# Rescheduling of the preparation work inside the 32-step adjacency load loop: staircase position, the gathers of sorted XW rows, and the fp16 split of the dense staircase factors

A Trainium2 kernel in raw Bass, reviewed for correctness before it was run.

## The reference

~~~python
import numpy as np
import jax
import jax.numpy as jnp
def _softmax(x, axis=-1):
    return jax.nn.softmax(x, axis=axis)
def _gelu(x):
    return jax.nn.gelu(x, approximate=True)
def _silu(x):
    return jax.nn.silu(x)
def _sigmoid(x):
    return jax.nn.sigmoid(x)
def _layernorm(x, axis=-1, eps=1e-05):
    m = jnp.mean(x, axis=axis, keepdims=True)
    v = jnp.var(x, axis=axis, keepdims=True)
    return (x - m) / jnp.sqrt(v + eps)
def _scatter_add(tgt, idx, src, axis=0):
    return tgt.at[idx].add(src)
def _segment_sum(src, seg, n):
    return jax.ops.segment_sum(src, seg, n)
kernel_name = 'mk_adj_resnorm_d1_adj_r2_5f6a17'
def setup_inputs(seed: int=0):
    np.random.seed(seed)
    _w = jnp.asarray
    def _rec_inputs():
        import jax
        import jax.numpy as jnp
        _gk = jax.random.key(seed)
        x = -9.806e-05 + 1 * jax.random.normal(jax.random.fold_in(_gk, 1), (2048, 128), jnp.float32)
        _a = jax.random.bernoulli(jax.random.fold_in(_gk, 2), 0.00195312, (2048, 2048))
        _a = jnp.logical_or(_a, jnp.swapaxes(_a, -1, -2))
        _a = jnp.logical_or(_a, jnp.eye(2048, dtype=bool))
        _af = _a.astype(jnp.float32)
        _af = _af * jax.random.uniform(jax.random.fold_in(_gk, 3), (2048, 2048), jnp.float32, 0.05, 1)
        adj = _af
        return (x, adj)
    x, adj = _rec_inputs()
    def _L0_gnn_setup():
        import jax, jax.numpy as jnp
        import numpy as np
        N_NODE = 2048
        N_FEA_IN = 128
        N_FEA_OUT = 128
        key = jax.random.key(seed)
        k_x, k_a, k_w, k_att = jax.random.split(key, 4)
        stdv_w = 1.0 / np.sqrt(N_FEA_OUT)
        stdv_a = 1.0 / np.sqrt(2 * N_FEA_OUT)
        X = jax.random.normal(k_x, (N_NODE, N_FEA_IN), dtype=jnp.float32)
        A = jax.random.uniform(k_a, (N_NODE, N_NODE), dtype=jnp.float32)
        W = jax.random.uniform(k_w, (N_FEA_IN, N_FEA_OUT), minval=-stdv_w, maxval=stdv_w, dtype=jnp.float32)
        a = jax.random.uniform(k_att, (1, 2 * N_FEA_OUT), minval=-stdv_a, maxval=stdv_a, dtype=jnp.float32)
        return {'X': X, 'A': A, 'W': W, 'a': a}
    _L0_gnn_all = _L0_gnn_setup()
    _L0_gnn_in = {k: v for k, v in _L0_gnn_all.items() if k in ('W', 'a')}
    del _L0_gnn_all
    return {'x': x, 'adj': adj, 'L0_gnn_W': _L0_gnn_in['W'], 'L0_gnn_a': _L0_gnn_in['a']}
def reference(x, adj, L0_gnn_W, L0_gnn_a):
    import jax
    import jax.numpy as jnp
    def _L0_gnn_ref(X, A, W, a):
        import jax, jax.numpy as jnp
        import numpy as np
        N_NODE = 2048
        N_FEA_IN = 128
        N_FEA_OUT = 128
        XW = jnp.matmul(X, W)
        f = W.shape[1]
        s_col = jnp.matmul(XW, a[0, :f])
        s_row = jnp.matmul(XW, a[0, f:])
        Z1 = jax.nn.leaky_relu(s_row[:, None] + s_col[None, :], negative_slope=0.01)
        den = jnp.exp(Z1)
        num = jnp.matmul(A, den)
        att = jnp.where(num != 0, den / jnp.where(num != 0, num, 1.0), 0.0)
        H = jnp.matmul(A, jnp.matmul(att, XW))
        return H
    x = _layernorm(x + _L0_gnn_ref(x, adj, L0_gnn_W, L0_gnn_a), axis=-1)
    return x
_drawn_inputs = setup_inputs
def setup_inputs(seed=0):
    import zlib
    import numpy as np
    out = dict(_drawn_inputs(seed))
    spreads = {}
    factors = {}
    for name, (base, spread) in spreads.items():
        noise = np.random.default_rng([zlib.crc32(name.encode()), seed]).standard_normal(out[name].shape)
        drawn = base * np.exp(spread * noise) if base else spread * noise
        out[name] = jnp.asarray(drawn.astype(out[name].dtype))
    for name, factor in factors.items():
        out[name] = (out[name] * factor).astype(out[name].dtype)
    return out
~~~

## The kernel before

This version passed the check below.

~~~python
import concourse.bass as bass
from concourse import mybir
from contextlib import ExitStack
import numpy as np
P = 128
W = 512
FEAT = 128
SLOPE = 0.01
EPS = 1e-5
TINY = 1e-18
NODES = 2048
NB = NODES // P
NS = 2 * NB - 1
BATCH = tuple((s, min(s + NB // 2, NS)) for s in range(0, NS, NB // 2))
STAIR = NB + 3
LOS = 4
R = 96
DSCALE = 8 * float(np.log(2.0))
def constants():
    q = np.arange(P)
    b = (q % 32) // NB
    cols = [np.where(b == 0, 1.0, SLOPE), np.where(b == 0, q % NB, -(q % NB)), 1.0 - b, -1.0 * b]
    rows = np.concatenate([np.arange(NB) + NB - 1.0, np.arange(NS) * 1.0])
    cst = np.concatenate([np.stack(cols, 1), np.broadcast_to(rows, (P, rows.size))], 1).astype(np.float32)
    before = (q[:, None] < q[None, :]).astype(np.float32)
    ids = np.stack(np.broadcast_arrays(np.arange(NB)[None, :], q[:, None]), 2).astype(np.float32)
    return cst, before, ids
def graph_attention_layernorm(nc, xT, x, adjT, w, wT, a2, cst, before, ids, out):
    F32 = mybir.dt.float32
    F16 = mybir.dt.float16
    BF16 = mybir.dt.bfloat16
    I32 = mybir.dt.int32
    U32 = mybir.dt.uint32
    ALU = mybir.AluOpType
    ACT = mybir.ActivationFunctionType
    AX = mybir.AxisListType
    N = NODES
    NC = N // W
    NP2 = NB // 2
    H = N // 2
    NG = 3
    ctx = ExitStack()
    with ctx:
        def sb(name, shape, dt=F32):
            return ctx.enter_context(nc.sbuf_tensor(name, shape, dt))
        def sem(name):
            return ctx.enter_context(nc.semaphore(name))
        def dram(name, shape, dt=F32):
            return nc.dram_tensor(name, shape, dt, kind="Internal").ap()
        Ahi = sb("Ahi", [P, NB, N], F16)
        Alo = sb("Alo", [P, NB, N], F16)
        stage = sb("stage", [P, NG * H])
        rrow = sb("rrow", [P, N])
        crow = sb("crow", [P, N])
        D = sb("D", [P, 2, NS, P], F16)
        xws = sb("xws", [P, N])
        tmp = sb("tmp", [P, N])
        wgt = sb("wgt", [P, N], F16)
        sums = sb("sums", [P, N], F16)
        E = sb("E", [P, 2, NB, R], F16)
        rcol = sb("rcol", [P, NB])
        ccol = sb("ccol", [P, NB])
        rs = sb("rs", [P, NB])
        cs = sb("cs", [P, NB])
        rank = sb("rank", [P, 2, NB])
        ranku = sb("ranku", [P, NB], U32)
        rest = sb("rest", [P, NB])
        perm = sb("perm", [P, 2, 3, NB], U32)
        onesb = sb("onesb", [P, 1], BF16)
        rslot = sb("rslot", [P, NS])
        cstt = sb("cstt", [P, 4 + NB + NS])
        ident = sb("ident", [P, P])
        a2s = sb("a2s", [P, 2])
        xwp = sb("xwp", [P, 2, FEAT])
        ends = sb("ends", [P, 2, NB])
        sc = sb("sc", [P, 8])
        t16 = sb("t16", [P, 4, NB])
        eexp = sb("eexp", [P, 2, NB])
        steps = sb("steps", [P, 2, NS])
        lohi = sb("lohi", [P, 2, NB], I32)
        jk = sb("jk", [P, NS], I32)
        mask = sb("mask", [P, NB])
        epst = sb("epst", [P, 2])
        stats = sb("stats", [P, NB, 6])
        mv = sb("mv", [P, NB, 2])
        rstd = sb("rstd", [P, NB])
        cj = sb("cj", [P, 2])
        z16 = sb("z16", [P, P], F16)
        xTs = tmp
        wTs = stage[:, N:N + FEAT]
        ws = stage[:, N + FEAT:N + 2 * FEAT]
        wa = stage[:, N + 2 * FEAT:N + 4 * FEAT].rearrange("p (i q) -> p i q", i=2)
        vals = xws[:, 0:5 * NB].bitcast(BF16).rearrange("p (i b v) -> p i b v", i=2, v=5)
        sorted5 = xws[:, 128:128 + 10 * NB].rearrange("p (i b v) -> p i b v", i=2, v=5)
        tie = xws[:, 384:384 + 3 * P // 2].bitcast(BF16).rearrange("p (i q) -> p i q", i=3)
        tri = xws[:, 640:640 + P]
        idt = xws[:, 768:768 + 2 * NB].rearrange("p (b v) -> p b v", v=2)
        flags = [D[:, :, :, :].rearrange("p a s j -> p (a s j)")[:, i * N:(i + 1) * N].bitcast(BF16) for i in range(3)]
        ramp16 = wgt
        st = [stage[:, g * H:(g + 1) * H] for g in range(NG)]
        q_t = [crow[:, 0:W], crow[:, W:2 * W]]
        lz_t = [crow[:, 2 * W:3 * W], crow[:, 3 * W:4 * W]]
        L_t = [stage[:, 0:W], stage[:, W:2 * W]]
        att = [stage[:, (2 + i) * W:(3 + i) * W] for i in range(4)]
        BT = rrow
        Bn = crow
        Bs = xws
        B16 = D[:, :, 0:NB, :]
        HT = rrow
        xs = stage[:, 0:N]
        y = crow[:, :].rearrange("p (b f) -> p b f", b=NB)
        d_xw = dram("d_xw", [N, FEAT])
        d_rs = dram("d_rs", [P, NB])
        d_b = dram("d_b", [N, FEAT])
        ps = ctx.enter_context(nc.psum_tensor("ps", [P, 8, W], F32))
        num = [ps[:, c, :] for c in range(NC)]
        bt = [ps[:, NC + c, :] for c in range(NC)]
        names = """in_w in_x in_c p_wa wa_sb p_row p_col r_even r_odd row_c rcol_sb ccol_sb p_xw xw_sb xw_out const
            ramp vals0 vals1 flags flags_used tied ranked ranked_sb placed found perm_r perm_c rs_out
            ends_in crow_t crow_sb slots_ready mask_ready
            g0 g1 g2 hi_done lo_dve lo_pool e_zero e_ready p_sums sums_hi sums_sb m_ready e_exp v jk_ready d_z d_lz d_exp d_hi d_lo
            w_exp w_m w_hi w_lo xws_in
            cj_ready num_ready q_ready lz_ready sq_done ln_done sub_done exp_done att_ready bt_added xwp_ready
            bt_sb b_t b_sb b_out b_in0 b_in1 bhi_done blo_done ht ht_sb h_t x_in var std y_ready stored""".split()
        S = {n: sem(n) for n in names}
        block = ctx.enter_context(nc.Block())
        def wait_lo(engine, n):
            engine.wait_ge(S["lo_dve"], n + 1 - (n + 1) // LOS)
            if n + 1 >= LOS:
                engine.wait_ge(S["lo_pool"], (n + 1) // LOS)
        def batch(i):
            s0, s1 = BATCH[i]
            o = (i % 2) * (N // 2)
            return (tmp[:, o:o + (s1 - s0) * P], [D[:, d, s0:s1, :].rearrange("p s j -> p (s j)") for d in range(2)], s1)
        def c_steps(n):
            if n < NB // 2:
                return range(2 * n, 2 * n + 2)
            n -= 1
            return range(2 * n, 2 * n + 2) if NB // 2 <= n < NB else range(0)
        @block.sync
        def _(sp):
            sp.dma_start(wTs[:, :], wT).then_inc(S["in_w"], 16)
            sp.dma_start(a2s[:, :], a2).then_inc(S["in_w"], 16)
            sp.dma_start(xTs[:, :], xT).then_inc(S["in_x"], 16)
            sp.dma_start(ws[:, :], w).then_inc(S["in_x"], 16)
            sp.dma_start(tri[:, :], before).then_inc(S["in_c"], 16)
            sp.dma_start(idt[:, :, :], ids).then_inc(S["in_c"], 16)
            sp.dma_start(cstt[:, :], cst).then_inc(S["in_c"], 16)
            sp.wait_ge(S["xw_sb"], 1)
            sp.dma_start(d_xw.rearrange("(b p) f -> p b f", p=P), stage[:, 0:N].rearrange("p (b f) -> p b f", b=NB)
                         ).then_inc(S["xw_out"], 16)
            sp.wait_ge(S["perm_r"], 1)
            sp.dma_start(d_rs, rs[:, :]).then_inc(S["rs_out"], 16)
            sp.wait_ge(S["rs_out"], 16)
            sp.dma_start(ends[:, 0, :], d_rs[0:1, :].to_broadcast([P, NB])).then_inc(S["ends_in"], 16)
            sp.dma_start(ends[:, 1, :], d_rs[P - 1:P, :].to_broadcast([P, NB])).then_inc(S["ends_in"], 16)
            sp.wait_ge(S["bt_added"], NB * NC)
            sp.dma_start(xs.rearrange("p (b f) -> p b f", b=NB), x.rearrange("(b p) f -> p b f", p=P)).then_inc(S["x_in"], 16)
            sp.wait_ge(S["b_out"], 16 * NB)
            for g in range(2):
                sp.dma_start(Bs[:, g * N // 2:(g + 1) * N // 2].rearrange("p (b f) -> p b f", b=NB // 2),
                             d_b.rearrange("(b p) f -> p b f", p=P)[:, g * NB // 2:(g + 1) * NB // 2, :]).then_inc(S[f"b_in{g}"], 16)
            for c in range(NC):
                sp.wait_ge(S["y_ready"], c + 1)
                sp.dma_start(out.rearrange("(b p) f -> p b f", p=P)[:, 4 * c:4 * c + 4, :],
                             y[:, 4 * c:4 * c + 4, :]).then_inc(S["stored"], 16)
            sp.wait_ge(S["stored"], 16 * NC)
        @block.gpsimd
        def _(pool):
            nc.gpsimd.memset(ident[:, :], 1.0).then_inc(S["const"], 1)
            nc.gpsimd.memset(epst[:, 0:1], EPS).then_inc(S["const"], 1)
            nc.gpsimd.memset(epst[:, 1:2], TINY).then_inc(S["const"], 1)
            nc.gpsimd.memset(E[:, :, :, :], 0.0).then_inc(S["e_zero"], 1)
            pool.wait_ge(S["const"], 3)
            nc.gpsimd.affine_select(out=ident[:, :], in_=ident[:, :], compare_op=ALU.is_equal, fill=0.0, base=0,
                                    pattern=[[-1, P]], channel_multiplier=1).then_inc(S["const"], 1)
            nc.gpsimd.iota(ramp16[:, :], pattern=[[1, N]], base=0, channel_multiplier=0,
                           allow_small_or_imprecise_dtypes=True).then_inc(S["ramp"], 1)
            nc.gpsimd.memset(onesb[:, :], 1.0).then_inc(S["const"], 1)
            pool.wait_ge(S["perm_r"], 1)
            pool.wait_ge(S["xw_out"], 16)
            rows = adjT.rearrange("k (h i) -> (k h) i", h=2)
            def fetch(n):
                b, h = divmod(n, 2)
                if n >= NG:
                    wait_lo(pool, n - NG)
                nc.gpsimd.indirect_dma_start(
                    out=st[n % NG], out_offset=None, in_=rows,
                    in_offset=bass.IndirectOffsetOnAxis(ap=perm[:, 0, h, b:b + 1], axis=0)).then_inc(S[f"g{n % NG}"], 16)
            for n in range(NG):
                fetch(n)
            for n in range(2 * NB):
                b, h = divmod(n, 2)
                if n % LOS == LOS - 1:
                    pool.wait_ge(S["hi_done"], n + 1)
                    nc.gpsimd.tensor_tensor(Alo[:, b, h * H:(h + 1) * H], st[n % NG], Ahi[:, b, h * H:(h + 1) * H],
                                            ALU.subtract).then_inc(S["lo_pool"], 1)
                if n + NG < 2 * NB:
                    fetch(n + NG)
                if n == STAIR + 1:
                    pool.wait_ge(S["mask_ready"], 1)
                    pool.wait_ge(S["w_exp"], 1)
                    w3 = tmp[0:R, :].rearrange("p (b j) -> p b j", b=NB)
                    nc.gpsimd.tensor_tensor(w3, w3, mask[0:R, :].unsqueeze(2).to_broadcast([R, NB, P]), ALU.mult
                                            ).then_inc(S["w_m"], 1)
                if STAIR + 3 <= n < STAIR + 11:
                    for b in range(2 * (n - STAIR - 3), 2 * (n - STAIR - 2)):
                        nc.gpsimd.indirect_dma_start(
                            out=xws[:, b * FEAT:(b + 1) * FEAT], out_offset=None, in_=d_xw,
                            in_offset=bass.IndirectOffsetOnAxis(ap=perm[:, 1, 2, b:b + 1], axis=0)).then_inc(S["xws_in"], 16)
            pool.wait_ge(S["d_z"], NS)
            def pair(J0, first):
                for u in range(2):
                    for c in range(NC):
                        t = (J0 + u) * NC + c
                        if c == 0:
                            if not first:
                                pool.wait_ge(S["q_ready"], t - NC)
                            nc.gpsimd.tensor_copy(cj[:, u:u + 1], cs[:, bass.ds(J0 + u, 1)]).then_inc(S["cj_ready"], 1)
                            pool.wait_ge(S["cj_ready"], J0 + u + 1)
                        if not (first and u == 0 and c < 2):
                            pool.wait_ge(S["lz_ready"], t - 1)
                        nc.gpsimd.tensor_tensor(q_t[c % 2], rrow[:, c * W:(c + 1) * W],
                                                cj[:, u:u + 1].to_broadcast([P, W]), ALU.add).then_inc(S["q_ready"], 1)
            pair(0, True)
            with pool.Fori(1, NP2) as p:
                pair(2 * p, False)
            for b in range(NB):
                if b % 4 == 0:
                    pool.wait_ge(S["b_sb"], b // 4 + 1)
                nc.gpsimd.indirect_dma_start(
                    out=d_b, out_offset=bass.IndirectOffsetOnAxis(ap=ranku[:, b:b + 1], axis=0),
                    in_=Bn[:, b * FEAT:(b + 1) * FEAT], in_offset=None).then_inc(S["b_out"], 16)
        def transpose_back(pe, c):
            pe.wait_ge(S["ht_sb"], c + 1)
            for b in range(4 * c, 4 * c + 4):
                mm = nc.tensor.transpose(num[c][:, (b % 4) * P:(b % 4 + 1) * P], HT[:, b * P:(b + 1) * P], ident[:, :])
            mm.then_inc(S["h_t"], 1)
        @block.tensor
        def _(pe):
            pe.wait_ge(S["in_w"], 32)
            nc.tensor.matmul(bt[0][:, 0:2], wTs[:, :], a2s[:, :], start=True, stop=True).then_inc(S["p_wa"], 1)
            pe.wait_ge(S["in_x"], 32)
            pe.wait_ge(S["wa_sb"], 1)
            pe.wait_ge(S["const"], 4)
            for i in (1, 0):
                if i == 0:
                    pe.wait_ge(S["r_even"], 2)
                    pe.wait_ge(S["r_odd"], 2)
                for c in range(NC):
                    nc.tensor.matmul(num[c], wa[:, i, :], xTs[:, c * W:(c + 1) * W], start=True, stop=True).then_inc(S["p_row"], 1)
                if i == 0:
                    pe.wait_ge(S["row_c"], 1)
                for b in range(NB):
                    if i and b % 4 == 0:
                        h, c = divmod(b // 4, 2)
                        pe.wait_ge(S["r_odd"] if c else S["r_even"], h + 1)
                    mm = nc.tensor.transpose(bt[2 + i][:, 32 * b:32 * b + 32], (rrow if i else crow)[0:32, b * P:(b + 1) * P],
                                             ident[0:32, 0:32])
                mm.then_inc(S["p_col"], 1)
            for b in range(NB):
                mm = nc.tensor.matmul(num[b // 4][:, (b % 4) * P:(b % 4 + 1) * P], xTs[:, b * P:(b + 1) * P], ws[:, :],
                                      start=True, stop=True)
            mm.then_inc(S["p_xw"], 1)
            def sort_step(i, step):
                f = i * 2 * NB + step
                fl = flags[f % 3]
                b = step % NB
                if i and b == 0:
                    pe.wait_ge(S["ranked_sb"] if step < NB else S["placed"], 1)
                pe.wait_ge(S["flags"], f + 1)
                for kb in range(NB):
                    if step < NB:
                        mm = nc.tensor.matmul(bt[0][:, kb:kb + 1], fl[:, kb * P:(kb + 1) * P], onesb[:, :],
                                              start=(b == 0 and kb == 0), stop=(b == NB - 1), skip_group_check=True)
                    else:
                        mm = nc.tensor.matmul(bt[1][:, 5 * kb:5 * kb + 5], fl[:, kb * P:(kb + 1) * P], vals[:, i, b, :],
                                              start=(b == 0 and kb == 0), stop=(b == NB - 1), skip_group_check=True)
                if step < NB:
                    mm = nc.tensor.matmul(bt[0][:, b:b + 1], tie[:, f % 3, :], onesb[:, :], start=False, stop=(b == NB - 1),
                                          skip_group_check=True)
                mm.then_inc(S["flags_used"], 1)
            pe.wait_ge(S["const"], 5)
            for step in range(2 * NB):
                sort_step(0, step)
            pe.wait_ge(S["xw_sb"], 1)
            for n in range(2 * NB):
                for step in c_steps(n):
                    sort_step(1, step)
                if n == NB + 2:
                    pe.wait_ge(S["perm_c"], 1)
                    for b in range(NB):
                        mm = nc.tensor.matmul(bt[b // 4][:, (b % 4) * P:(b % 4 + 1) * P], cs[:, b:b + 1].to_broadcast([P, P]),
                                              ident[:, :], start=True, stop=True)
                    mm.then_inc(S["crow_t"], 1)
                if n == 0:
                    pe.wait_ge(S["e_ready"], 2)
                b, h = divmod(n, 2)
                wait_lo(pe, n)
                for c in (2 * h, 2 * h + 1):
                    for i, (e, a) in enumerate(((0, Ahi), (0, Alo), (1, Ahi))):
                        mm = nc.tensor.matmul(ps[0:R, c, :], E[:, e, b, :], a[:, b, c * W:(c + 1) * W],
                                              start=(b == 0 and i == 0), stop=(b == NB - 1 and i == 2))
                if b == NB - 1:
                    mm.then_inc(S["p_sums"], 1)
            def add_bt(J, u, c, first, last):
                t = J * NC + c
                if c == 0:
                    pe.wait_ge(S["xwp_ready"], J + 1)
                pe.wait_ge(S["att_ready"], t + 1)
                nc.tensor.matmul(bt[c], xwp[:, u, :], att[c], start=first, stop=last).then_inc(S["bt_added"], 1)
            pe.wait_ge(S["w_lo"], 1)
            pe.wait_ge(S["d_lo"], len(BATCH))
            LAG = 3
            def ends_of(J):
                return (pe.value_load(lohi[0:1, 0, bass.ds(J, 1)], min_val=0, max_val=NB - 1),
                        pe.value_load(lohi[0:1, 1, bass.ds(J, 1)], min_val=1, max_val=NB))
            def pair(J0, first, last):
                for u in range(2):
                    J = J0 + u
                    if u == 0:
                        lo, hi1 = ends_of(J)
                    else:
                        lo, hi1 = lo_next, hi1_next
                    for c in range(NC):
                        if u == 0 and c == NC - 1:
                            lo_next, hi1_next = ends_of(J + 1)
                        t = J * NC + c
                        if first and u == 0:
                            pe.wait_ge(S["sums_sb"], c + 1)
                        else:
                            pe.wait_ge(S["att_ready"], t - NC + 1)
                        nc.tensor.matmul(num[c], wgt[0:R, bass.ds(J * P, P)], sums[0:R, c * W:(c + 1) * W],
                                         start=True, stop=False, skip_group_check=True)
                        with pe.Fori(lo, hi1) as k:
                            slot = J + (NB - 1) - k
                            for i, (d, a) in enumerate(((0, Ahi), (0, Alo), (1, Ahi))):
                                nc.tensor.matmul(num[c], D[:, d, bass.ds(slot, 1), :], a[:, bass.ds(k, 1), c * W:(c + 1) * W],
                                                 start=False, stop=(i == 2), skip_group_check=True)
                        nc.tensor.matmul(num[c][:, 0:1], z16[:, :], z16[:, 0:1], start=False, stop=True,
                                         skip_group_check=True).then_inc(S["num_ready"], 1)
                        if not (first and u == 0 and c < LAG):
                            pu, pc = divmod(u * NC + c - LAG, NC)
                            add_bt(J0 + pu, pu % 2, pc, first and pu == 0, last and pu == 1)
            pair(0, True, False)
            with pe.Fori(1, NP2 - 1) as p:
                pair(2 * p, False, False)
            pair(NB - 2, False, True)
            def transpose_b(c):
                pe.wait_ge(S["bt_sb"], c + 1)
                for b in range(4 * c, 4 * c + 4):
                    mm = nc.tensor.transpose(num[c][:, (b % 4) * P:(b % 4 + 1) * P], BT[:, b * P:(b + 1) * P], ident[:, :])
                mm.then_inc(S["b_t"], 1)
            for c in range(NC - LAG, NC):
                add_bt(NB - 1, 1, c, False, True)
                transpose_b(c - 1)
            transpose_b(NC - 1)
            for c in range(NC):
                for k in range(NB):
                    if c == 0 and k % (NB // 2) == 0:
                        pe.wait_ge(S["blo_done"], k // (NB // 2) + 1)
                    for i, (d, a) in enumerate(((0, Ahi), (0, Alo), (1, Ahi))):
                        mm = nc.tensor.matmul(bt[c], B16[:, d, k, :], a[:, k, c * W:(c + 1) * W],
                                              start=(k == 0 and i == 0), stop=(k == NB - 1 and i == 2))
                mm.then_inc(S["ht"], 1)
                if c:
                    transpose_back(pe, c - 1)
            transpose_back(pe, NC - 1)
        @block.scalar
        def _(act):
            nc.scalar.preload_act_table_set("natural_log_exp_and_others")
            for c in (0, 2):
                act.wait_ge(S["p_row"], c + 1)
                nc.scalar.copy(rrow[:, c * W:(c + 1) * W], num[c]).then_inc(S["r_even"], 1)
            act.wait_ge(S["p_row"], 2 * NC)
            nc.scalar.copy(crow[:, :], ps[:, 0:4, :].rearrange("p c w -> p (c w)")).then_inc(S["row_c"], 1)
            act.wait_ge(S["p_xw"], 1)
            nc.scalar.copy(stage[:, 0:N], ps[:, 0:4, :].rearrange("p c w -> p (c w)")).then_inc(S["xw_sb"], 1)
            act.wait_ge(S["m_ready"], 1)
            nc.scalar.activation(eexp[:, 0, :], rs[:, :], ACT.Exp, bias=sc[:, 0:1]).then_inc(S["e_exp"], 1)
            nc.scalar.activation(eexp[:, 1, :], rs[:, :], ACT.Exp, bias=sc[:, 1:2], scale=SLOPE).then_inc(S["e_exp"], 1)
            for n in range(2 * NB):
                b, h = divmod(n, 2)
                act.wait_ge(S[f"g{n % NG}"], 16 * (n // NG + 1))
                nc.scalar.copy(Ahi[:, b, h * H:(h + 1) * H], st[n % NG]).then_inc(S["hi_done"], 1)
                if n == NB + 2:
                    act.wait_ge(S["crow_t"], 1)
                    nc.scalar.copy(crow[:, :], ps[:, 4:8, :].rearrange("p c w -> p (c w)")).then_inc(S["crow_sb"], 1)
                if n == STAIR + 1:
                    act.wait_ge(S["slots_ready"], 1)
                    nc.scalar.activation(tmp[0:R, :], crow[0:R, :], ACT.Exp, bias=sc[0:R, 6:7], scale=cstt[0:R, 0:1]
                                         ).then_inc(S["w_exp"], 1)
                    jc = nc.values_load_multi_w_load_instructions(
                        jk[0:1, :], engines=[mybir.EngineType.Activation], min_val=0, max_val=(NB - 1) * P,
                        skip_runtime_bounds_check_because="a multiple of 128 below N")[1]
                if n == STAIR + 2:
                    act.wait_ge(S["w_m"], 1)
                    nc.scalar.copy(wgt[0:R, :], tmp[0:R, :]).then_inc(S["w_hi"], 1)
                for i in range(len(BATCH)):
                    z, (hi16, _), s1 = batch(i)
                    if n == STAIR + 3 + 2 * i:
                        if i == 0:
                            act.wait_ge(S["w_lo"], 1)
                        if i >= 2:
                            act.wait_ge(S["d_lo"], i - 1)
                        for s in range(BATCH[i][0], s1):
                            o = (s - BATCH[i][0]) * P
                            nc.scalar.activation(z[:, o:o + P], crow[:, bass.ds(jc[s], P)], ACT.Identity, bias=rslot[:, s:s + 1]
                                                 ).then_inc(S["d_z"], 1)
                    if n == STAIR + 4 + 2 * i:
                        act.wait_ge(S["d_lz"], i + 1)
                        nc.scalar.activation(z, z, ACT.Exp, bias=sc[:, 5:6]).then_inc(S["d_exp"], 1)
                        act.wait_ge(S["d_exp"], i + 1)
                        nc.scalar.copy(hi16, z).then_inc(S["d_hi"], 1)
            for c in range(NC):
                act.wait_ge(S["p_sums"], c // 2 + 1)
                nc.scalar.copy(sums[0:R, c * W:(c + 1) * W], ps[0:R, c, :]).then_inc(S["sums_hi"], 1)
            act.wait_ge(S["xws_in"], 16 * NB)
            def exp_of(t, c):
                act.wait_ge(S["sub_done"], t + 1)
                nc.scalar.activation(L_t[c % 2], L_t[c % 2], ACT.Exp, bias=sc[:, 4:5]).then_inc(S["exp_done"], 1)
            def pair(J0, first):
                for u in range(2):
                    J = J0 + u
                    for c in range(NC):
                        t = J * NC + c
                        if c == 0:
                            if not first:
                                act.wait_ge(S["bt_added"], (J - 1) * NC)
                            nc.scalar.copy(xwp[:, u, :], xws[:, bass.ds(J * FEAT, FEAT)]).then_inc(S["xwp_ready"], 1)
                        act.wait_ge(S["num_ready"], t + 1)
                        if not (first and u == 0 and c < 2):
                            act.wait_ge(S["att_ready"], t - 1)
                        nc.scalar.activation(L_t[c % 2], num[c], ACT.Square, scale=1.0 / 256).then_inc(S["sq_done"], 1)
                        act.wait_ge(S["sq_done"], t + 1)
                        nc.scalar.activation(L_t[c % 2], L_t[c % 2], ACT.Ln, bias=epst[:, 1:2]).then_inc(S["ln_done"], 1)
                        if not (first and u == 0 and c == 0):
                            exp_of(t - 1, c + 1)
            pair(0, True)
            with act.Fori(1, NP2) as p:
                pair(2 * p, False)
            exp_of(NB * NC - 1, 1)
            def b_out(c):
                act.wait_ge(S["b_t"], c + 1)
                nc.scalar.activation(Bn[:, c * W:(c + 1) * W], num[c], ACT.Identity).then_inc(S["b_sb"], 1)
            for c in range(NC):
                act.wait_ge(S["bt_added"], (NB - 1) * NC + c + 1)
                nc.scalar.activation(BT[:, c * W:(c + 1) * W], bt[c], ACT.Identity).then_inc(S["bt_sb"], 1)
                if c:
                    b_out(c - 1)
            b_out(NC - 1)
            for g in range(2):
                act.wait_ge(S[f"b_in{g}"], 16)
                nc.scalar.copy(B16[:, 0, g * NB // 2:(g + 1) * NB // 2, :].rearrange("p b f -> p (b f)"),
                               Bs[:, g * N // 2:(g + 1) * N // 2]).then_inc(S["bhi_done"], 1)
            for c in range(NC):
                act.wait_ge(S["ht"], c + 1)
                nc.scalar.copy(HT[:, c * W:(c + 1) * W], bt[c]).then_inc(S["ht_sb"], 1)
            for c in range(NC):
                act.wait_ge(S["var"], c + 1)
                nc.scalar.activation(rstd[:, 4 * c:4 * c + 4], mv[:, 4 * c:4 * c + 4, 1], ACT.Sqrt, bias=epst[:, 0:1]
                                     ).then_inc(S["std"], 1)
        @block.vector
        def _(dve):
            chain = [0]
            def link(ins):
                chain[0] += 1
                ins.then_inc(S["v"], 1)
                dve.wait_ge(S["v"], chain[0])
            V = nc.vector
            dve.wait_ge(S["p_wa"], 1)
            V.tensor_copy(wa[:, :, :], bt[0][:, 0:2].unsqueeze(2).to_broadcast([P, 2, P])).then_inc(S["wa_sb"], 1)
            for c in (1, 3):
                dve.wait_ge(S["p_row"], c + 1)
                V.tensor_copy(rrow[:, c * W:(c + 1) * W], num[c]).then_inc(S["r_odd"], 1)
            dve.wait_ge(S["in_c"], 48)
            link(V.memset(z16[:, :], 0.0))
            def values(i, col):
                link(V.tensor_copy(vals[:, i, :, 0:2], idt[:, :, :]))
                link(V.tensor_copy(vals[:, i, :, 2], col[:, :]))
                link(V.tensor_tensor(rest[:, :], col[:, :], vals[:, i, :, 2], ALU.subtract))
                link(V.tensor_copy(vals[:, i, :, 3], rest[:, :]))
                link(V.tensor_tensor(rest[:, :], rest[:, :], vals[:, i, :, 3], ALU.subtract))
                link(V.tensor_copy(vals[:, i, :, 4], rest[:, :]))
            def sort_step(i, row, col, step):
                f = i * 2 * NB + step
                fl = flags[f % 3]
                b = step % NB
                if f >= 3:
                    dve.wait_ge(S["flags_used"], f - 2)
                if step < NB:
                    v = col[:, b:b + 1]
                    m = (b + 1) * P
                    V.tensor_scalar(fl[:, 0:m], row[:, 0:m], v, None, ALU.is_lt)
                    if m < N:
                        V.tensor_scalar(fl[:, m:N], row[:, m:N], v, None, ALU.is_le)
                    V.scalar_tensor_tensor(tie[:, f % 3, :], row[:, b * P:m], v, tri[:, :], ALU.is_equal, ALU.mult
                                           ).then_inc(S["flags"], 1)
                else:
                    V.tensor_scalar(fl[:, :], ramp16[:, :], rank[:, i, b:b + 1], None, ALU.is_equal).then_inc(S["flags"], 1)
            def fetch_ranks(i):
                dve.wait_ge(S["flags_used"], i * 2 * NB + NB)
                if i == 0:
                    link(V.tensor_copy(ranku[:, :], bt[0][:, 0:NB]))
                V.tensor_copy(rank[:, i, :], bt[0][:, 0:NB]).then_inc(S["ranked_sb"], 1)
                dve.wait_ge(S["ranked_sb"], i + 1)
            def fetch_places(i, out_col, done):
                dve.wait_ge(S["flags_used"], (i + 1) * 2 * NB)
                s5 = sorted5[:, i, :, :]
                V.tensor_copy(s5.rearrange("p b v -> p (b v)"), bt[1][:, 0:5 * NB]).then_inc(S["placed"], 1)
                dve.wait_ge(S["placed"], i + 1)
                link(V.scalar_tensor_tensor(rest[:, :], s5[:, :, 0], float(P), s5[:, :, 1], ALU.mult, ALU.add))
                V.tensor_scalar(perm[:, i, 0, :], rest[:, :], 2.0, None, ALU.mult)
                V.tensor_scalar(perm[:, i, 1, :], rest[:, :], 2.0, 1.0, ALU.mult, ALU.add)
                link(V.tensor_copy(perm[:, i, 2, :], rest[:, :]))
                link(V.tensor_tensor(rest[:, :], s5[:, :, 3], s5[:, :, 4], ALU.add))
                V.tensor_tensor(out_col[:, :], rest[:, :], s5[:, :, 2], ALU.add).then_inc(S[done], 1)
                dve.wait_ge(S[done], 1)
            dve.wait_ge(S["p_col"], 1)
            V.tensor_copy(rcol[:, :], bt[3][:, 0:W:W // NB]).then_inc(S["rcol_sb"], 1)
            dve.wait_ge(S["rcol_sb"], 1)
            dve.wait_ge(S["r_even"], 2)
            dve.wait_ge(S["r_odd"], 2)
            dve.wait_ge(S["ramp"], 1)
            values(0, rcol)
            for step in range(2 * NB):
                if step == NB:
                    fetch_ranks(0)
                sort_step(0, rrow, rcol, step)
            fetch_places(0, rs, "perm_r")
            link(V.tensor_reduce(sc[:, 7:8], rrow[:, :], AX.X, ALU.max))
            link(V.tensor_scalar(sc[:, 0:1], sc[:, 7:8], -1.0, None, ALU.mult))
            V.tensor_scalar(sc[:, 1:2], sc[:, 7:8], -SLOPE, None, ALU.mult).then_inc(S["m_ready"], 1)
            dve.wait_ge(S["row_c"], 1)
            dve.wait_ge(S["p_col"], 2)
            V.tensor_copy(ccol[:, :], bt[2][:, 0:W:W // NB]).then_inc(S["ccol_sb"], 1)
            dve.wait_ge(S["ccol_sb"], 1)
            values(1, ccol)
            dve.wait_ge(S["e_exp"], 2)
            dve.wait_ge(S["e_zero"], 1)
            Ef = [E[:, d, :, :].rearrange("p b r -> p (b r)") for d in range(2)]
            for d in range(2):
                for g in range(3):
                    for br in range(2):
                        o = 32 * g + NB * br
                        dst = Ef[d][:, o:o + (R + 1) * (NB - 1) + 1:R + 1]
                        if d == 0:
                            i = V.tensor_copy(dst, eexp[:, br, :])
                        else:
                            i = V.tensor_tensor(dst, eexp[:, br, :], Ef[0][:, o:o + (R + 1) * (NB - 1) + 1:R + 1], ALU.subtract)
                i.then_inc(S["e_ready"], 1)
                dve.wait_ge(S["e_ready"], d + 1)
            def staircase():
                dve.wait_ge(S["ends_in"], 32)
                dve.wait_ge(S["crow_sb"], 1)
                rmax, rmin = ends[:, 0, :], ends[:, 1, :]
                cmax, cmin = crow[:, 0:N:P], crow[:, P - 1:N:P]
                link(V.tensor_tensor(sc[:, 2:3], ends[:, 0, 0:1], crow[:, 0:1], ALU.add))
                link(V.scalar_tensor_tensor(sc[:, 3:4], sc[:, 2:3], SLOPE, sc[:, 2:3], ALU.mult, ALU.max))
                link(V.tensor_scalar(sc[:, 4:5], sc[:, 3:4], -1.0, None, ALU.mult))
                link(V.tensor_scalar(sc[:, 5:6], sc[:, 3:4], -1.0, DSCALE, ALU.mult, ALU.add))
                link(V.scalar_tensor_tensor(sc[:, 6:7], ends[:, 0, 0:1], cstt[:, 0:1], sc[:, 5:6], ALU.mult, ALU.add))
                jk3 = tmp[:, 0:NB * NB].rearrange("p (j k) -> p j k", j=NB)
                for o, (re, ce, op) in enumerate(((rmin, cmin, ALU.is_gt), (rmax, cmax, ALU.is_le))):
                    link(V.tensor_tensor(jk3, ce.unsqueeze(2).to_broadcast([P, NB, NB]), re.unsqueeze(1).to_broadcast([P, NB, NB]), ALU.add))
                    link(V.tensor_scalar(jk3, jk3, 0.0, None, op))
                    link(V.tensor_reduce(t16[:, o, :], jk3, AX.X, ALU.add))
                lo, hi = t16[:, 0, :], t16[:, 1, :]
                link(V.tensor_scalar(lo, lo, float(NB - 1), None, ALU.min))
                link(V.tensor_scalar(hi, hi, -1.0, float(NB - 1), ALU.mult, ALU.add))
                link(V.tensor_tensor(hi, hi, lo, ALU.max))
                link(V.tensor_copy(lohi[:, 0, :], lo))
                link(V.tensor_scalar(lohi[:, 1, :], hi, 1.0, None, ALU.add))
                link(V.tensor_scalar(t16[:, 2, :], lo, cstt[:, 2:3], None, ALU.mult))
                link(V.scalar_tensor_tensor(t16[:, 2, :], hi, cstt[:, 3:4], t16[:, 2, :], ALU.mult, ALU.add))
                V.tensor_scalar(mask[:, :], t16[:, 2, :], cstt[:, 1:2], None, ALU.is_gt).then_inc(S["mask_ready"], 1)
                dve.wait_ge(S["mask_ready"], 1)
            def staircase_slots():
                lo = t16[:, 0, :]
                link(V.tensor_tensor(t16[:, 2, :], cstt[:, 4:4 + NB], lo, ALU.subtract))
                s3 = tmp[:, 0:NS * NB].rearrange("p (s j) -> p s j", s=NS)
                ramp = cstt[:, 4 + NB:4 + NB + NS]
                link(V.tensor_tensor(s3, t16[:, 2, :].unsqueeze(1).to_broadcast([P, NS, NB]),
                                     ramp.unsqueeze(2).to_broadcast([P, NS, NB]), ALU.is_lt))
                link(V.tensor_reduce(steps[:, 0, :], s3, AX.X, ALU.add))
                link(V.tensor_scalar(steps[:, 0, :], steps[:, 0, :], float(NB - 1), None, ALU.min))
                link(V.tensor_tensor(steps[:, 1, :], steps[:, 0, :], ramp, ALU.subtract))
                link(V.tensor_scalar(steps[:, 1, :], steps[:, 1, :], float(NB - 1), 0.0, ALU.add, ALU.max))
                link(V.tensor_scalar(steps[:, 1, :], steps[:, 1, :], float(NB - 1), None, ALU.min))
                link(V.tensor_scalar(jk[:, :], steps[:, 0, :], float(P), None, ALU.mult))
                link(V.tensor_tensor(s3, steps[:, 1, :].unsqueeze(2).to_broadcast([P, NS, NB]),
                                     ramp[:, 0:NB].unsqueeze(1).to_broadcast([P, NS, NB]), ALU.is_equal))
                link(V.tensor_tensor(s3, s3, rs[:, :].unsqueeze(1).to_broadcast([P, NS, NB]), ALU.mult))
                V.tensor_reduce(rslot[:, :], s3, AX.X, ALU.add).then_inc(S["slots_ready"], 1)
            def leaky_relu(i):
                z, _, s1 = batch(i)
                dve.wait_ge(S["d_z"], s1)
                V.scalar_tensor_tensor(z, z, SLOPE, z, ALU.mult, ALU.max).then_inc(S["d_lz"], 1)
            def den_lo(i):
                z, (hi16, lo16), _ = batch(i)
                dve.wait_ge(S["d_hi"], i + 1)
                V.tensor_tensor(lo16, z, hi16, ALU.subtract).then_inc(S["d_lo"], 1)
            for n in range(2 * NB):
                if n == NB // 2:
                    fetch_ranks(1)
                for step in c_steps(n):
                    sort_step(1, crow, ccol, step)
                if n == NB + 1:
                    fetch_places(1, cs, "perm_c")
                if n == STAIR:
                    staircase()
                if n == STAIR + 1:
                    staircase_slots()
                if n == STAIR + 3:
                    dve.wait_ge(S["w_hi"], 1)
                    V.tensor_tensor(wgt[64:R, :], tmp[64:R, :], wgt[64:R, :], ALU.subtract).then_inc(S["w_lo"], 1)
                for i in range(len(BATCH)):
                    if n == STAIR + 4 + 2 * i:
                        leaky_relu(i)
                    if n == STAIR + 6 + 2 * i:
                        den_lo(i)
                if n % LOS < LOS - 1:
                    b, h = divmod(n, 2)
                    dve.wait_ge(S["hi_done"], n + 1)
                    V.tensor_tensor(Alo[:, b, h * H:(h + 1) * H], st[n % NG], Ahi[:, b, h * H:(h + 1) * H],
                                    ALU.subtract).then_inc(S["lo_dve"], 1)
            for c in range(NC):
                dve.wait_ge(S["sums_hi"], c + 1)
                V.tensor_tensor(sums[32:64, c * W:(c + 1) * W], ps[32:64, c, :], sums[32:64, c * W:(c + 1) * W],
                                ALU.subtract).then_inc(S["sums_sb"], 1)
            def att_of(t, c, first):
                dve.wait_ge(S["exp_done"], t + 1)
                if not first:
                    dve.wait_ge(S["bt_added"], t - NC + 1)
                V.scalar_tensor_tensor(att[c], num[c], 1.0 / 256, L_t[c % 2], ALU.mult, ALU.mult).then_inc(S["att_ready"], 1)
            def pair(J0, first):
                for u in range(2):
                    J = J0 + u
                    for c in range(NC):
                        t = J * NC + c
                        dve.wait_ge(S["q_ready"], t + 1)
                        if not (first and u == 0 and c < 2):
                            dve.wait_ge(S["sub_done"], t - 1)
                        V.scalar_tensor_tensor(lz_t[c % 2], q_t[c % 2], SLOPE, q_t[c % 2], ALU.mult, ALU.max).then_inc(S["lz_ready"], 1)
                        dve.wait_ge(S["lz_ready"], t + 1)
                        dve.wait_ge(S["ln_done"], t + 1)
                        V.tensor_tensor(L_t[c % 2], lz_t[c % 2], L_t[c % 2], ALU.subtract).then_inc(S["sub_done"], 1)
                        if not (first and u == 0 and c == 0):
                            att_of(t - 1, (c - 1) % NC, first and (u == 0 or c == 0))
            pair(0, True)
            with dve.Fori(1, NP2) as p:
                pair(2 * p, False)
            att_of(NB * NC - 1, NC - 1, False)
            for g in range(2):
                dve.wait_ge(S["bhi_done"], g + 1)
                gb = slice(g * NB // 2, (g + 1) * NB // 2)
                V.tensor_tensor(B16[:, 1, gb, :].rearrange("p b f -> p (b f)"), Bs[:, g * N // 2:(g + 1) * N // 2],
                                B16[:, 0, gb, :].rearrange("p b f -> p (b f)"), ALU.subtract).then_inc(S["blo_done"], 1)
            dve.wait_ge(S["x_in"], 16)
            dve.wait_ge(S["b_out"], 16 * NB)
            for c in range(NC):
                dve.wait_ge(S["h_t"], c + 1)
                blocks = range(4 * c, 4 * c + 4)
                yc = y[:, 4 * c:4 * c + 4, :].rearrange("p b f -> p (b f)")
                link(V.tensor_tensor(yc, xs[:, c * W:(c + 1) * W], num[c], ALU.add))
                for b in blocks:
                    i = V.bn_stats(stats[:, b, :], y[:, b, :])
                link(i)
                for b in blocks:
                    i = V.bn_aggr(mv[:, b, :], stats[:, b, :])
                i.then_inc(S["var"], 1)
                dve.wait_ge(S["std"], c + 1)
                link(V.reciprocal(rstd[:, 4 * c:4 * c + 4], rstd[:, 4 * c:4 * c + 4]))
                for b in blocks:
                    i = V.tensor_scalar(y[:, b, :], y[:, b, :], mv[:, b, 0:1], rstd[:, b:b + 1], ALU.subtract, ALU.mult)
                i.then_inc(S["y_ready"], 1)
def kernel(x, adj, L0_gnn_W, L0_gnn_a):
    import concourse.bacc as bacc
    from concourse.bass_utils import run_bass_kernel_spmd
    x, w, a = np.asarray(x), np.asarray(L0_gnn_W), np.asarray(L0_gnn_a)
    cst, before, ids = constants()
    arrays = {
        "xT": np.ascontiguousarray(x.T),
        "x": np.ascontiguousarray(x),
        "adjT": np.ascontiguousarray(np.asarray(adj).T),
        "w": np.ascontiguousarray(w),
        "wT": np.ascontiguousarray(w.T),
        "a2": np.ascontiguousarray(a.reshape(2, FEAT).T),
        "cst": np.ascontiguousarray(cst),
        "before": before,
        "ids": np.ascontiguousarray(ids),
    }
    nc = bacc.Bacc("TRN2", target_bir_lowering=False, num_devices=1)
    args = [nc.dram_tensor(n, v.shape, mybir.dt.from_np(v.dtype), kind="ExternalInput").ap() for n, v in arrays.items()]
    args.append(nc.dram_tensor("out", x.shape, mybir.dt.float32, kind="ExternalOutput").ap())
    graph_attention_layernorm(nc, *args)
    r = run_bass_kernel_spmd(nc, [arrays], core_ids=[0])
    return r.results[0]["out"]
~~~

## The change

The change rebalances the engines while the adjacency rows stream in. The gathers of sorted `xws` rows start as soon as the column permutation exists, so they no longer bunch up at the end of the load loop. The high-half copy of each `D` batch moves from ScalarE to VectorE, which then writes both fp16 halves in `den_halves`. The staircase stage moves one step later to make room for the earlier gathers.

~~~diff
--- before.py
+++ after.py
@@ -11,9 +11,9 @@
 NODES = 2048
 NB = NODES // P
 NS = 2 * NB - 1
 BATCH = tuple((s, min(s + NB // 2, NS)) for s in range(0, NS, NB // 2))
-STAIR = NB + 3
+STAIR = NB + 4
 LOS = 4
 R = 96
 DSCALE = 8 * float(np.log(2.0))
 def constants():
@@ -202,10 +202,12 @@
                     pool.wait_ge(S["w_exp"], 1)
                     w3 = tmp[0:R, :].rearrange("p (b j) -> p b j", b=NB)
                     nc.gpsimd.tensor_tensor(w3, w3, mask[0:R, :].unsqueeze(2).to_broadcast([R, NB, P]), ALU.mult
                                             ).then_inc(S["w_m"], 1)
-                if STAIR + 3 <= n < STAIR + 11:
-                    for b in range(2 * (n - STAIR - 3), 2 * (n - STAIR - 2)):
+                if n == NB + 2:
+                    pool.wait_ge(S["perm_c"], 1)
+                if NB + 2 <= n < NB + 2 + NB // 2:
+                    for b in range(2 * (n - NB - 2), 2 * (n - NB - 1)):
                         nc.gpsimd.indirect_dma_start(
                             out=xws[:, b * FEAT:(b + 1) * FEAT], out_offset=None, in_=d_xw,
                             in_offset=bass.IndirectOffsetOnAxis(ap=perm[:, 1, 2, b:b + 1], axis=0)).then_inc(S["xws_in"], 16)
             pool.wait_ge(S["d_z"], NS)
@@ -396,9 +398,9 @@
                 if n == STAIR + 2:
                     act.wait_ge(S["w_m"], 1)
                     nc.scalar.copy(wgt[0:R, :], tmp[0:R, :]).then_inc(S["w_hi"], 1)
                 for i in range(len(BATCH)):
-                    z, (hi16, _), s1 = batch(i)
+                    z, _, s1 = batch(i)
                     if n == STAIR + 3 + 2 * i:
                         if i == 0:
                             act.wait_ge(S["w_lo"], 1)
                         if i >= 2:
@@ -409,10 +411,8 @@
                                                  ).then_inc(S["d_z"], 1)
                     if n == STAIR + 4 + 2 * i:
                         act.wait_ge(S["d_lz"], i + 1)
                         nc.scalar.activation(z, z, ACT.Exp, bias=sc[:, 5:6]).then_inc(S["d_exp"], 1)
-                        act.wait_ge(S["d_exp"], i + 1)
-                        nc.scalar.copy(hi16, z).then_inc(S["d_hi"], 1)
             for c in range(NC):
                 act.wait_ge(S["p_sums"], c // 2 + 1)
                 nc.scalar.copy(sums[0:R, c * W:(c + 1) * W], ps[0:R, c, :]).then_inc(S["sums_hi"], 1)
             act.wait_ge(S["xws_in"], 16 * NB)
@@ -595,11 +595,12 @@
             def leaky_relu(i):
                 z, _, s1 = batch(i)
                 dve.wait_ge(S["d_z"], s1)
                 V.scalar_tensor_tensor(z, z, SLOPE, z, ALU.mult, ALU.max).then_inc(S["d_lz"], 1)
-            def den_lo(i):
+            def den_halves(i):
                 z, (hi16, lo16), _ = batch(i)
-                dve.wait_ge(S["d_hi"], i + 1)
+                dve.wait_ge(S["d_exp"], i + 1)
+                link(V.tensor_copy(hi16, z))
                 V.tensor_tensor(lo16, z, hi16, ALU.subtract).then_inc(S["d_lo"], 1)
             for n in range(2 * NB):
                 if n == NB // 2:
                     fetch_ranks(1)
@@ -617,9 +618,9 @@
                 for i in range(len(BATCH)):
                     if n == STAIR + 4 + 2 * i:
                         leaky_relu(i)
                     if n == STAIR + 6 + 2 * i:
-                        den_lo(i)
+                        den_halves(i)
                 if n % LOS < LOS - 1:
                     b, h = divmod(n, 2)
                     dve.wait_ge(S["hi_done"], n + 1)
                     V.tensor_tensor(Alo[:, b, h * H:(h + 1) * H], st[n % NG], Ahi[:, b, h * H:(h + 1) * H],
~~~

## The check

The check is the build for the chip, then a run in the instruction-level simulator with its race detector on. The run must end, and the outputs must be finite and agree with the reference within bounds. The ways it can end:

A. it passes
B. a data race: two accesses to the same memory (SBUF, PSUM or DRAM) that nothing orders, a PSUM bank conflict among them
C. a semaphore race: a wait that different increments can meet, or an increment or clear that is not ordered with a wait and can change what the wait sees
D. deadlock or hang: instructions wait on each other for ever, whether the build finds the cycle, the simulator stops, or the run times out
E. NaN or inf turns up in an output or on the way
F. wrong values: finite, but they differ from the reference by more than the check allows
G. a read of memory that was never written or still holds another tile's data, or an access out of bounds
H. the build refuses the kernel: no space, an operand or instruction that the hardware rules do not allow, or a check of the builder such as low-precision accumulation
I. the chip stops the program with an error

## The review, before the run

**Step schedule after the move (least trusted).** `NB` is 16, so all four compute engines unroll `for n in range(2 * NB)`, with n from 0 to 31. `NS` is 31, so `BATCH` holds four entries: (0,8), (8,16), (16,24), (24,31). With `STAIR = NB + 4 = 20` the batch stages land as follows.

- ScalarE `d_z`, at `n == STAIR + 3 + 2 * i`: 23, 25, 27, 29.
- ScalarE exp, at `n == STAIR + 4 + 2 * i`: 24, 26, 28, 30.
- VectorE `leaky_relu`, at `n == STAIR + 4 + 2 * i`: 24, 26, 28, 30.
- VectorE `den_halves`, at `n == STAIR + 6 + 2 * i`: 26, 28, 30, **32**.

The last value is outside the loop. With the old `STAIR = 19` it was 31, the final trip, so there was no slack. No code after the loop drains the remaining batch. `den_halves(3)` is therefore never emitted.

**Count on `d_lo`.** Only `den_halves` increments it, once per batch, so it stops at 3. ScalarE's `act.wait_ge(S["d_lo"], i - 1)` needs at most 2 and passes. TensorE's `pe.wait_ge(S["d_lo"], len(BATCH))` needs 4 and never passes.

TensorE then issues no attention matmul and `num_ready` stays 0. ScalarE stops at `act.wait_ge(S["num_ready"], t + 1)`, VectorE at `ln_done`, and GpSimd at `lz_ready` after its first two `q_t` writes. SP stops at `bt_added`. All five engines are stuck. `D` slots 24 to 30 also lack their values, but the PE wait blocks any read of them.

**Earlier trips, checked for an earlier failure.**

- `xws` overlays `vals`, `sorted5`, `tie`, `tri` and `idt`. The gathers now begin at n = 18 behind `pool.wait_ge(S["perm_c"], 1)`. `perm_c` is raised by the last read of `sorted5`, after VectorE waited for `flags_used` = 64. That covers every PE read of `vals` and `tie`, and the linked `values(1, ccol)` reads of `idt`. Ordered.
- `perm[:, 1, 2, :]` is linked before `perm_c`, and `d_xw` is covered by the early `xw_out` wait. Safe.
- The gathers run over n = 18 to 25, two blocks each, b = 0 to 15. That is 16 increments of 16, matching `act.wait_ge(S["xws_in"], 16 * NB)`.
- The `perm_c` wait cannot block. `fetch(21)` at n = 18 already needs VectorE's low half of step 18, which follows `fetch_places` at n = 17.
- The staircase chain is consistent. `crow_sb` comes at 18, `staircase` at 20, and slots, `w_exp` and `w_m` at 21. `w_hi` follows at 22 and `w_lo` at 23. ScalarE raises `hi_done` before each of its waits, so there is no cycle here.
- `den_halves` waits for `d_exp`, links the copy into `hi16`, then subtracts. `d_lo` orders both reads of `z` before ScalarE reuses that half of `tmp` for batch i + 2. Safe.
- `D` overlays `flags`. VectorE waited for all 64 `flags_used` before it writes `D`. Safe.
- `d_hi` has no producer left and also no waiter.
- Pool's `d_z` wait of 31 is met at n = 29.
- Numerics: the fp16 rounding copy and the residual are the same arithmetic on another engine.
- Build: the new VectorE copy is an ordinary fp32 to fp16 SBUF copy, and no new space is allocated.

Nothing found stops the run before TensorE's wait for the fourth `d_lo`.

Chances: A 2%, B 1%, C 1%, D 94%, E 0.5%, F 0.5%, G 0.5%, H 0.3%, I 0.2%.

Forecast: D.

## The result

The version deadlocked.

~~~text
DeadlockException: Deadlock detected!
simulate(): machine quiescent with 14 timeline(s) still parked — deadlock:
  core 0 I-1909: parked on SemWait { wait: SyncWait { sync_type: semaphore, id: 153, ant_name: Some("d_lo"), wait_mode: sem_ge_imm, wait_value: Some(4), wait_reg: None }, receive_overhead_ns: 12 }
  core 0 I-319: parked on SemWait { wait: SyncWait { sync_type: semaphore, id: 162, ant_name: Some("lz_ready"), wait_mode: sem_ge_imm, wait_value: Some(2), wait_reg: None }, receive_overhead_ns: 35 }
  core 0 I-320: parked on DeviceAcquire { device: Engine { engine: Pool, component: WAIT_STAGE }, role: OTHER, parts: DeviceParts { mask: 65535, mode: 0 } }
  core 0 I-322: parked on DeviceAcquire { device: Engine { engine: Pool, component: WAIT_STAGE }, role: OTHER, parts: DeviceParts { mask: 65535, mode: 0 } }
  core 0 I-3621: parked on SemWait { wait: SyncWait { sync_type: semaphore, id: 160, ant_name: Some("num_ready"), wait_mode: sem_ge_imm, wait_value: Some(1), wait_reg: None }, receive_overhead_ns: 8 }
  core 0 I-3623: parked on DeviceAcquire { device: Engine { engine: Activation, component: WAIT_STAGE }, role: OTHER, parts: DeviceParts { mask: 65535, mode: 0 } }
  core 0 I-3625: parked on DeviceAcquire { device: Engine { engine: Activation, component: WAIT_STAGE }, role: OTHER, parts: DeviceParts { mask: 65535, mode: 0 } }
  core 0 I-3627: parked on DeviceAcquire { device: Engine { engine: Activation, component: WAIT_STAGE }, role: OTHER, parts: DeviceParts { mask: 65535, mode: 0 } }
  core 0 I-3629: parked on DeviceAcquire { device: Engine { engine: Activation, component: WAIT_STAGE }, role: OTHER, parts: DeviceParts { mask: 65535, mode: 0 } }
  core 0 I-3631: parked on DeviceAcquire { device: Engine { engine: Activation, component: WAIT_STAGE }, role: OTHER, parts: DeviceParts { mask: 65535, mode: 0 } }
  core 0 I-4252: parked on SemWait { wait: SyncWait { sync_type: semaphore, id: 164, ant_name: Some("ln_done"), wait_mode: sem_ge_imm, wait_value: Some(1), wait_reg: None }, receive_overhead_ns: 7 }
  core 0 I-4254: parked on DeviceAcquire { device: Engine { engine: DVE, component: WAIT_STAGE }, role: OTHER, parts: DeviceParts { mask: 65535, mode: 0 } }
  core 0 I-4256: parked on DeviceAcquire { device: Engine { engine: DVE, component: WAIT_STAGE }, role: OTHER, parts: DeviceParts { mask: 65535, mode: 0 } }
  core 0 I-67: parked on SemWait { wait: SyncWait { sync_type: semaphore, id: 168, ant_name: Some("bt_added"), wait_mode: sem_ge_imm, wait_value: Some(64), wait_reg: None }, receive_overhead_ns: 0 }
[cut]
~~~

## The repair

A later version passed the same check. Against the failing version:

~~~diff
--- before.py
+++ after.py
@@ -618,7 +618,7 @@
                 for i in range(len(BATCH)):
                     if n == STAIR + 4 + 2 * i:
                         leaky_relu(i)
-                    if n == STAIR + 6 + 2 * i:
+                    if n == STAIR + 5 + 2 * i:
                         den_halves(i)
                 if n % LOS < LOS - 1:
                     b, h = divmod(n, 2)
~~~

## Why

**The fault.** `STAIR = NB + 4` is 20, while the VectorE guard stayed at `if n == STAIR + 6 + 2 * i:`. `NS` is 31 and `BATCH` steps by `NB // 2` = 8, so there are four batches, i = 0 to 3. The guard asks for n = 26, 28, 30 and 32, but the loop is `for n in range(2 * NB):`, which ends at 31. `den_halves(3)` is therefore never emitted, and no line after the loop picks it up. With the old `STAIR` of 19 the same offset gave 25, 27, 29 and 31, so the last batch sat on the final trip.

**How the message comes about.** The only increment of `d_lo` is in `den_halves`, once per batch, so it stops at 3. TensorE's `pe.wait_ge(S["d_lo"], len(BATCH))` stands after its load loop and before its first `pair`. It asks for 4. The report shows exactly this: `d_lo` with `wait_value: Some(4)`.

VectorE's calls of `den_halves`, which raise `d_lo`, all lie inside its own load loop. The report has it parked on `ln_done`, which stands after that loop, so it has already passed them. This is a missing increment and not a ring of engines. The other waits follow from it:

- ScalarE is parked on `num_ready` >= 1, which TensorE raises only in `pair`.
- VectorE is parked on `ln_done` >= 1, which ScalarE raises after that `num_ready` wait.
- GpSimd is parked on `lz_ready` >= 2. VectorE made one `lz_t` tile (t = 0) and then stopped. That one increment admits GpSimd's t = 2, whose wait is `t - 1` = 1, and t = 3 needs 2.
- SP is parked on `bt_added` >= 64, which is `NB * NC`, and TensorE raises it in `add_bt`.

The nine `DeviceAcquire` lines are on the GpSimd, ScalarE and VectorE wait stages, each of which also has one of the parked semaphore waits.

**The repair.** One line changes: the offset goes from `STAIR + 6` to `STAIR + 5`. The trips become 25, 27, 29 and 31, the same trips as in the version that passed earlier. All four calls are emitted and `d_lo` reaches 4.

This cures the fault, because the fourth batch's `hi16` and `lo16` are now written and TensorE's wait still demands them. Lowering the wait to 3 would have removed this stop and left slots 24 to 30 in `D` without their values (not run).

The earlier trip is still ordered. `den_halves(i)` waits for `d_exp` >= i + 1, which ScalarE raises at `STAIR + 4 + 2 * i`, one trip before. The later reuse of `tmp` still waits on `d_lo` through `i - 1`.

**What has nothing to do with it.** The repaired version keeps the early `xws` gathers with their `perm_c` wait, the removal of ScalarE's `hi16` copy and the new linked VectorE copy, and it passes. It also keeps `STAIR = NB + 4`, which made the fault together with the old offset of 6. The now unused semaphore `d_hi` also stays.

**What is not settled.** The report does not print the value that `d_lo` had reached; 3 comes from counting the code. Putting `STAIR` back to `NB + 3` alone would also give four calls by the same arithmetic, but that is not run. The repaired schedule again ends on trip 31, so it has no spare trip.

## On a chip

Yes, by the code: TensorE would wait for a fourth increment that no instruction in the program makes, so the kernel would never finish. The Trainium skill's page "Debugging Trainium Hangs" lists unsatisfiable semaphore waits among the causes of a kernel-level hang; no chip run is shown.

## The review in hindsight

The review named the fault and the right letter. The deciding step was listing the trips as numbers, "26, 28, 30, **32**", against a loop that ends at 31, and then comparing three increments of `d_lo` with TensorE's wait for 4. It also checked that ScalarE's `i - 1` waits need at most 2, which explains why the stop comes at TensorE and not inside the load loop.

One detail is wrong: "GpSimd at `lz_ready` after its first two `q_t` writes". VectorE raises `lz_ready` to 1 before it stops at `ln_done`. That lets GpSimd through its t = 2 wait of `t - 1` = 1, so it makes a third write and parks at t = 3, as the report's `wait_value: Some(2)` shows. Counting VectorE's first trip up to its `ln_done` wait would have given this. The forecast does not depend on it.

## What to carry to other kernels

When a constant that positions stages inside an unrolled loop is moved, write out the trip number of every guard derived from it, for the last batch, and compare it with the loop's last trip. An equality guard that falls past the end drops its work silently at build time. Here the loss showed as a semaphore that stops short; where no wait counts the dropped work, it can leave stale or unwritten data instead. Then count the emitted increments of each such semaphore against its largest wait. In a deadlock report, look first for a parked wait whose remaining increments do not exist anywhere in the program, since the other waits may merely follow from it.
